# Separate SBUF tiles and semaphores for the last block's value loads in a raw Bass masked-attention kernel

A Trainium2 kernel in raw Bass, reviewed for correctness before it was run.

## The reference

~~~python
import numpy as np
import jax
import jax.numpy as jnp
def _softmax(x, axis=-1):
    return jax.nn.softmax(x, axis=axis)
def _gelu(x):
    return jax.nn.gelu(x, approximate=True)
def _silu(x):
    return jax.nn.silu(x)
def _sigmoid(x):
    return jax.nn.sigmoid(x)
def _layernorm(x, axis=-1, eps=1e-05):
    m = jnp.mean(x, axis=axis, keepdims=True)
    v = jnp.var(x, axis=axis, keepdims=True)
    return (x - m) / jnp.sqrt(v + eps)
def _scatter_add(tgt, idx, src, axis=0):
    return tgt.at[idx].add(src)
def _segment_sum(src, seg, n):
    return jax.ops.segment_sum(src, seg, n)
kernel_name = 'mk_rec_standalone_d1_rec_r8_fbc810'
def setup_inputs(seed: int=0):
    np.random.seed(seed)
    _w = jnp.asarray
    def _rec_inputs():
        import jax
        import jax.numpy as jnp
        _rk = jax.random.key(seed)
        r_target_key = -0.00154741 + 1.00114 * jax.random.normal(jax.random.fold_in(_rk, 1), (512, 64), jnp.float32)
        r_item_keys = -0.00010897 + 0.999902 * jax.random.normal(jax.random.fold_in(_rk, 2), (512, 200, 64), jnp.float32)
        r_item_values = 0.000157846 + 1.00013 * jax.random.normal(jax.random.fold_in(_rk, 3), (512, 200, 64), jnp.float32)
        r_mask = jax.random.randint(jax.random.fold_in(_rk, 4), (512, 200), 0, 2, jnp.int32)
        return (r_target_key, r_item_keys, r_item_values, r_mask)
    r_target_key, r_item_keys, r_item_values, r_mask = _rec_inputs()
    def _L0_rec_setup():
        import jax, jax.numpy as jnp
        import numpy as np
        B, L, D = (512, 200, 64)
        key = jax.random.key(seed)
        ks = jax.random.split(key, 7)
        target_key = jax.random.normal(ks[0], (B, D), dtype=jnp.float32)
        item_keys = jax.random.normal(ks[1], (B, L, D), dtype=jnp.float32)
        item_values = jax.random.normal(ks[2], (B, L, D), dtype=jnp.float32)
        mask = jax.random.randint(ks[3], (B, L), 0, 2, dtype=jnp.int32)
        scale = 1.0 / np.sqrt(D)
        W_target = jax.random.uniform(ks[4], (D, D), jnp.float32, -scale, scale)
        W_item = jax.random.uniform(ks[5], (D, D), jnp.float32, -scale, scale)
        W_value = jax.random.uniform(ks[6], (D, D), jnp.float32, -scale, scale)
        return {'target_key': target_key, 'item_keys': item_keys, 'item_values': item_values, 'mask': mask, 'W_target': W_target, 'W_item': W_item, 'W_value': W_value}
    _L0_rec_all = _L0_rec_setup()
    _L0_rec_in = {k: v for k, v in _L0_rec_all.items() if k in ('W_target', 'W_item', 'W_value')}
    del _L0_rec_all
    return {'r_target_key': r_target_key, 'r_item_keys': r_item_keys, 'r_item_values': r_item_values, 'r_mask': r_mask, 'L0_rec_W_target': _L0_rec_in['W_target'], 'L0_rec_W_item': _L0_rec_in['W_item'], 'L0_rec_W_value': _L0_rec_in['W_value']}
def reference(r_target_key, r_item_keys, r_item_values, r_mask, L0_rec_W_target, L0_rec_W_item, L0_rec_W_value):
    import jax
    import jax.numpy as jnp
    def _L0_rec_ref(target_key, item_keys, item_values, mask, W_target, W_item, W_value):
        import jax, jax.numpy as jnp
        import numpy as np
        B, L, D = (512, 200, 64)
        scaler = jnp.float32(D) ** 0.5
        q = target_key @ W_target.T
        k = jnp.einsum('bld,ed->ble', item_keys, W_item)
        v = jnp.einsum('bld,ed->ble', item_values, W_value)
        scores = jnp.einsum('bd,bld->bl', q, k) / scaler
        scores = scores + -100000000.0 * (1.0 - mask.astype(scores.dtype))
        w = jax.nn.softmax(scores, axis=1)
        return jnp.einsum('bl,bld->bd', w, v)
    y = _L0_rec_ref(r_target_key, r_item_keys, r_item_values, r_mask, L0_rec_W_target, L0_rec_W_item, L0_rec_W_value)
    return y
_drawn_inputs = setup_inputs
def setup_inputs(seed=0):
    import zlib
    import numpy as np
    out = dict(_drawn_inputs(seed))
    spreads = {}
    factors = {}
    for name, (base, spread) in spreads.items():
        noise = np.random.default_rng([zlib.crc32(name.encode()), seed]).standard_normal(out[name].shape)
        drawn = base * np.exp(spread * noise) if base else spread * noise
        out[name] = jnp.asarray(drawn.astype(out[name].dtype))
    for name, factor in factors.items():
        out[name] = (out[name] * factor).astype(out[name].dtype)
    return out
~~~

## The kernel before

This version passed the check below.

~~~python
from contextlib import ExitStack
import concourse.bass as bass
from concourse import mybir
ALU = mybir.AluOpType
ACT = mybir.ActivationFunctionType
F32 = mybir.dt.float32
AX_X = mybir.AxisListType.X
P = 128
GRP = 4
GU = P // GRP
NT = 2
QUADS = GU // 4
QUADS_T = QUADS // NT
OCT = 8
OCTS = GU // OCT
OCTS_T = OCTS // NT
PAIRS_T = GU // 2 // NT
FULL = 128
HALF = 64
EIGHTH = 8
REPS = P // EIGHTH
PITCH_Q = GU + 4
PITCH_O = GU + OCT
PITCH_OH = GU + 2 * OCT
PITCH_P = GU + 2
LATE = GU // NT
QUARTER = 32
MASKED = 1.0e8
ROUND = 16
def masked_attention_kernel(nc, first, keys, values_a, values_b, out):
    B, D = out.shape
    L = FULL + HALF + EIGHTH
    NBLK = B // P
    VB = 2 * D
    OB = OCT * D
    QB = 2 * L
    KCOLS = QUADS_T * GRP * QB
    W_TARGET = KCOLS
    W_ITEM = W_TARGET + D
    TARGETS = W_ITEM + D
    W_VALUE = TARGETS + B // 2
    MASK = W_VALUE + D
    FIRST = MASK + NBLK * L
    assert tuple(first.shape) == (P, FIRST)
    assert 2 * D == P and B == 4 * P
    A_HALF = OB
    A_FULL = A_HALF + GRP * OB
    A_COLS = A_FULL + OCTS_T * GRP * OB
    B_FULL = GRP * OB
    B_COLS = B_FULL + OCTS_T * GRP * OB
    CUTS = (0, 5, 7, PAIRS_T)
    out_blocks = out.rearrange("(n u) d -> n u d", u=P)
    with ExitStack() as ctx:
        def sb(name, shape, dt=F32):
            return ctx.enter_context(nc.sbuf_tensor(name, shape, dt))
        def psum(name, shape):
            return ctx.enter_context(nc.psum_tensor(name, shape, F32))
        def sem(name):
            return ctx.enter_context(nc.semaphore(name))
        key_room = sb("key_room", [P, KCOLS + FIRST])
        first_tile = key_room[:, KCOLS:]
        key_slot = (key_room[:, KCOLS:2 * KCOLS], key_room[:, 0:KCOLS])
        w_target = first_tile[:, W_TARGET:W_ITEM]
        w_item = first_tile[:, W_ITEM:TARGETS]
        targets = first_tile[:, TARGETS:W_VALUE]
        w_value_twice = first_tile[:, W_VALUE:MASK]
        mask = first_tile[:, MASK:FIRST].bitcast(mybir.dt.int32)
        value_a = sb("value_a", [P, A_COLS])
        value_b = sb("value_b", [P, B_COLS])
        w_both = sb("w_both", [P, 2 * D])
        mask_bias = sb("mask_bias", [P, NBLK, L])
        ident = sb("ident", [P, P])
        own_octet = sb("own_octet", [P, GRP, NT, OCTS_T, OCT])
        place_in_quad = sb("place_in_quad", [P, 4])
        in_pair = sb("in_pair", [P, 2])
        parity = sb("parity", [P, 2])
        in_octet = sb("in_octet", [P, OCT])
        sta_query = sb("sta_query", [P, GRP, QUADS, PITCH_Q])
        sta_full = sb("sta_full", [P, GRP, OCTS, PITCH_O])
        sta_half = sb("sta_half", [P, GRP, NT, PITCH_OH])
        sta_eighth = sb("sta_eighth", [P, P])
        late_full = sb("late_full", [P, GRP, LATE + PAIRS_T * PITCH_P])
        late_single = sb("late_single", [P, GRP, 2 * GU])
        w_value_other = sb("w_value_other", [P, D])
        second_biased = sb("second_biased", [P, L])
        biased = sb("biased", [P, L])
        neg_max = sb("neg_max", [P, 1])
        expd = sb("expd", [P, L])
        half_twice = sb("half_twice", [P, 2, HALF])
        eighth_again = sb("eighth_again", [P, REPS, EIGHTH])
        exp_sum = sb("exp_sum", [P, NBLK])
        inv_sum = sb("inv_sum", [P, NBLK])
        context_slots = sb("context_slots", [P, OCT, D])
        context = sb("context", [P, D])
        context_even = sb("context_even", [P, D])
        context_rest = sb("context_rest", [P, D])
        turned_rest = sb("turned_rest", [P, D])
        turned_single = sb("turned_single", [P, D])
        context_t = sb("context_t", [D, P])
        result = sb("result", [P, NBLK, D])
        ps_query = [psum(f"ps_query{h}", [P, B // 2]) for h in range(2)]
        ps_scores = psum("ps_scores", [P, 512])
        ps_turn_full = psum("ps_turn_full", [P, 512])
        ps_turn_rest = psum("ps_turn_rest", [P, 512])
        ps_context = psum("ps_context", [P, 512])
        ps_late = psum("ps_late", [P, 512])
        ps_small = psum("ps_small", [P, 512])
        ps_full_t = ps_turn_full[:, 0:P]
        ps_half_t = ps_turn_rest[:, 0:P]
        ps_eighth_t = ps_turn_rest[:, P:2 * P]
        ps_w_both = ps_small[:, 256:256 + 2 * D]
        ps_context_t = ps_small[:, 0:P]
        ps_single = ps_query[0][:, 0:D]
        ps_project = ps_small[:, P:P + D]
        s_key = [sem(f"s_key{s}") for s in range(NT)]
        s_octet_piece = [sem(f"s_octet_piece{k}") for k in range(OCTS_T)]
        s_value = [sem(f"s_value{s}") for s in range(NT)]
        s_value_piece = [sem(f"s_value_piece{c}") for c in range(len(CUTS))]
        s_key_used = sem("s_key_used")
        s_value_used = sem("s_value_used")
        s_fill = sem("s_fill")
        s_ident = sem("s_ident")
        s_own = sem("s_own")
        s_places = sem("s_places")
        s_query_zero = sem("s_query_zero")
        s_full_zero = sem("s_full_zero")
        s_half_zero = sem("s_half_zero")
        s_late_zero = sem("s_late_zero")
        s_both = sem("s_both")
        s_both_copied = sem("s_both_copied")
        s_query = sem("s_query")
        s_sta_query = sem("s_sta_query")
        s_mask_bias = sem("s_mask_bias")
        s_second = sem("s_second")
        s_biased = sem("s_biased")
        s_neg_max = sem("s_neg_max")
        s_exp = sem("s_exp")
        s_half_twice = sem("s_half_twice")
        s_eighth_again = sem("s_eighth_again")
        s_inv_sum = sem("s_inv_sum")
        s_turn_full = sem("s_turn_full")
        s_turn_rest = sem("s_turn_rest")
        s_sta_full = sem("s_sta_full")
        s_sta_rest = sem("s_sta_rest")
        s_late_done = sem("s_late_done")
        s_late_full = sem("s_late_full")
        s_slots = sem("s_slots")
        s_context = sem("s_context")
        s_late_single = sem("s_late_single")
        s_single_done = sem("s_single_done")
        s_other = sem("s_other")
        s_context_even = sem("s_context_even")
        s_context_rest = sem("s_context_rest")
        s_turned_rest = sem("s_turned_rest")
        s_turned_single = sem("s_turned_single")
        s_context_t = sem("s_context_t")
        s_context_t_copied = sem("s_context_t_copied")
        s_project = sem("s_project")
        s_result = sem("s_result")
        s_stored = sem("s_stored")
        block = ctx.enter_context(nc.Block())
        @block.sync
        def _(sp):
            def load_keys(n):
                for s in range(NT):
                    if n > 0:
                        sp.wait_ge(s_key_used, NT * (n - 1) + s + 1)
                    if n == 0 and s == 0:
                        sp.dma_start(first_tile, first).then_inc(s_key[s], 16)
                    else:
                        sp.dma_start(key_slot[s], keys[n * NT + s - 1]).then_inc(s_key[s], 16)
            def load_values_a(n):
                if n > 0:
                    sp.wait_ge(s_value_used, NT * (n - 1) + 1)
                if n < NBLK - 1:
                    sp.dma_start(value_a[:], values_a[n]).then_inc(s_value[0], 16)
                else:
                    for k in range(OCTS_T):
                        begin = A_FULL + k * GRP * OB
                        end = begin + GRP * OB
                        sp.dma_start(value_a[:, begin:end], values_a[n][:, begin:end]).then_inc(s_octet_piece[k], 16)
                    sp.dma_start(value_a[:, 0:A_FULL], values_a[n][:, 0:A_FULL]).then_inc(s_value[0], 16)
            def load_values_b(n):
                if n > 0:
                    sp.wait_ge(s_value_used, NT * n)
                if n < NBLK - 1:
                    sp.dma_start(value_b[:], values_b[n]).then_inc(s_value[1], 16)
                else:
                    begin = 0
                    for c, cut in enumerate(CUTS):
                        end = B_FULL + cut * GRP * VB
                        sp.dma_start(value_b[:, begin:end], values_b[n][:, begin:end]).then_inc(s_value_piece[c], 16)
                        begin = end
            for n in range(NBLK):
                load_keys(n)
                if n > 0:
                    load_values_b(n - 1)
                load_values_a(n)
            load_values_b(NBLK - 1)
        @block.gpsimd
        def _(pool):
            nc.gpsimd.memset(ident[:], 0.0).then_inc(s_fill, 1)
            pool.wait_ge(s_fill, 1)
            nc.gpsimd.affine_select(out=ident[:], in_=ident[:], compare_op=ALU.not_equal, fill=1.0, base=0,
                                    pattern=[[-1, P]], channel_multiplier=1).then_inc(s_ident, 1)
            nc.gpsimd.memset(sta_full[:], 0.0).then_inc(s_full_zero, 1)
            nc.gpsimd.memset(sta_half[:], 0.0).then_inc(s_half_zero, 1)
            nc.gpsimd.memset(own_octet[:], 1.0).then_inc(s_fill, 1)
            pool.wait_ge(s_fill, 2)
            def keep_rows(tile, columns, first_row, done):
                base, pattern = first_row
                nc.gpsimd.affine_select(out=columns, in_=columns, compare_op=ALU.is_ge, fill=0.0, base=-base,
                                        pattern=[[-step, count] for step, count in pattern],
                                        channel_multiplier=1).then_inc(s_fill, 1)
                pool.wait_ge(s_fill, done)
                nc.gpsimd.affine_select(out=columns, in_=columns, compare_op=ALU.is_ge, fill=0.0,
                                        base=base + EIGHTH - 1, pattern=[[step, count] for step, count in pattern],
                                        channel_multiplier=-1).then_inc(s_own, 1)
            octet_rows = [[OCTS_T * EIGHTH, GRP], [EIGHTH, OCTS_T], [0, OCT]]
            keep_rows(own_octet, own_octet[:, :, 0], (0, octet_rows), 3)
            keep_rows(own_octet, own_octet[:, :, 1], (HALF, octet_rows), 4)
            nc.gpsimd.memset(late_full[:], 0.0).then_inc(s_late_zero, 1)
            nc.gpsimd.memset(late_single[:], 0.0).then_inc(s_late_zero, 1)
            for n in range(NBLK):
                pool.wait_ge(s_exp, ROUND * (n + 1))
                if n > 0:
                    pool.wait_ge(s_turn_rest, n)
                nc.gpsimd.tensor_copy(half_twice[:], expd[:, FULL:FULL + HALF].unsqueeze(1).to_broadcast([P, 2, HALF])) \
                    .then_inc(s_half_twice, ROUND)
        @block.scalar
        def _(act):
            act.wait_ge(s_both, 2)
            nc.scalar.mul(w_both[:], ps_w_both, float(D) ** -0.5).then_inc(s_both_copied, 1)
            def place_odd_queries(n):
                if n == 0:
                    act.wait_ge(s_query_zero, 1)
                    act.wait_ge(s_query, 1)
                else:
                    act.wait_ge(s_query, 1)
                    act.wait_ge(s_key_used, NT * n)
                users = ps_query[n // 2][D:P, n % 2 * P:(n % 2 + 1) * P].rearrange("p (g i b e) -> p g i b e", g=GRP, b=2, e=2)
                nc.scalar.copy(sta_query[D:P, :, :, 1:4:2], users[:, :, :, :, 1]).then_inc(s_sta_query, ROUND // 2)
            def exponentials(n):
                act.wait_ge(s_neg_max, n + 1)
                if n > 0:
                    act.wait_ge(s_turn_full, n)
                    act.wait_ge(s_half_twice, ROUND * n)
                    act.wait_ge(s_eighth_again, ROUND * n)
                nc.scalar.activation(expd[:], biased[:], ACT.Exp, bias=neg_max[:, 0:1], scale=1.0,
                                     accum_out=exp_sum[:, n:n + 1]).then_inc(s_exp, ROUND)
            def place_full(n):
                if n == 0:
                    act.wait_ge(s_full_zero, 1)
                act.wait_ge(s_turn_full, n + 1)
                nc.scalar.copy(sta_full[:, :, :, 0:OCT], ps_full_t.rearrange("p (g o x) -> p g o x", g=GRP, x=OCT)) \
                    .then_inc(s_sta_full, ROUND)
            def place_late_full():
                act.wait_ge(s_late_zero, 2)
                nc.scalar.copy(
                    late_full[:, :, LATE:].rearrange("p g (i c) -> p g i c", c=PITCH_P)[:, :, :, 0:2],
                    ps_full_t.rearrange("p (g s i e) -> p g s i e", g=GRP, s=NT, e=2)[:, :, 1]).then_inc(s_late_full, 1)
                nc.scalar.copy(late_single[:, :, GU - 2::GU + 1],
                               ps_full_t.rearrange("p (g u) -> p g u", g=GRP)[:, :, GU - 2:GU]).then_inc(s_late_single, 1)
            def swap_value_weights():
                for q in range(P // QUARTER):
                    source = q + 1 - 2 * (q % 2)
                    nc.scalar.copy(w_value_other[q * QUARTER:(q + 1) * QUARTER, :],
                                   w_value_twice[source * QUARTER:(source + 1) * QUARTER, :]).then_inc(s_other, 1)
            def copy_context_t(n):
                act.wait_ge(s_context_t, n + 1)
                if n > 0:
                    act.wait_ge(s_project, n)
                nc.scalar.copy(context_t[:], ps_context_t[0:D, :]).then_inc(s_context_t_copied, ROUND)
            def finish(n):
                act.wait_ge(s_project, n + 1)
                act.wait_ge(s_inv_sum, n + 1)
                nc.scalar.activation(result[:, n, :], ps_project, ACT.Copy, scale=inv_sum[:, n:n + 1]) \
                    .then_inc(s_result, 1)
                act.wait_ge(s_result, n + 1)
                act.dma_start(out_blocks[n], result[:, n, :]).then_inc(s_stored, 16)
            place_odd_queries(0)
            swap_value_weights()
            for n in range(NBLK):
                exponentials(n)
                if n < NBLK - 1:
                    place_odd_queries(n + 1)
                place_full(n)
                if n == NBLK - 1:
                    place_late_full()
                if n > 0:
                    copy_context_t(n - 1)
                    finish(n - 1)
            finish(NBLK - 1)
            act.wait_ge(s_stored, 16 * NBLK)
        @block.vector
        def _(dve):
            nc.vector.memset(sta_query[:], 0.0).then_inc(s_query_zero, 1)
            dve.wait_ge(s_ident, 1)
            nc.vector.tensor_reduce(place_in_quad[:], ident[:].rearrange("p (q c) -> p c q", c=4), AX_X, ALU.add) \
                .then_inc(s_places, 1)
            nc.vector.tensor_reduce(in_octet[:], ident[:].rearrange("p (o x) -> p x o", x=OCT), AX_X, ALU.add) \
                .then_inc(s_places, 1)
            dve.wait_ge(s_places, 2)
            nc.vector.tensor_reduce(in_pair[:], place_in_quad[:].rearrange("p (b e) -> p b e", e=2), AX_X, ALU.add) \
                .then_inc(s_places, 1)
            nc.vector.tensor_reduce(parity[:], place_in_quad[:].rearrange("p (b e) -> p e b", e=2), AX_X, ALU.add) \
                .then_inc(s_places, 1)
            def place_even_queries(n):
                if n == 0:
                    dve.wait_ge(s_query_zero, 1)
                    dve.wait_ge(s_query, 1)
                else:
                    dve.wait_ge(s_query, 1)
                    dve.wait_ge(s_key_used, NT * n)
                users = ps_query[n // 2][0:D, n % 2 * P:(n % 2 + 1) * P].rearrange("p (g i b e) -> p g i b e", g=GRP, b=2, e=2)
                nc.vector.tensor_copy(sta_query[0:D, :, :, 0:4:2], users[:, :, :, :, 0]).then_inc(s_sta_query, ROUND // 2)
            def shift(n):
                dve.wait_ge(s_key_used, NT * (n + 1))
                if n == 0:
                    dve.wait_ge(s_mask_bias, 1)
                    dve.wait_ge(s_places, 4)
                else:
                    dve.wait_ge(s_exp, ROUND * n)
                nc.vector.scalar_tensor_tensor(second_biased[:], ps_scores[:, L:2 * L], in_pair[:, 1:2],
                                               mask_bias[:, n, :], ALU.mult, ALU.add).then_inc(s_second, 1)
                dve.wait_ge(s_second, n + 1)
                nc.vector.scalar_tensor_tensor(biased[:], ps_scores[:, 0:L], in_pair[:, 0:1],
                                               second_biased[:], ALU.mult, ALU.add).then_inc(s_biased, 1)
                dve.wait_ge(s_biased, n + 1)
                nc.vector.tensor_reduce(neg_max[:], biased[:], AX_X, ALU.max, negate=True).then_inc(s_neg_max, 1)
            def repeat_eighth(n):
                dve.wait_ge(s_exp, ROUND * (n + 1))
                if n > 0:
                    dve.wait_ge(s_turn_rest, n)
                nc.vector.tensor_copy(eighth_again[:],
                                      expd[:, FULL + HALF:L].unsqueeze(1).to_broadcast([P, REPS, EIGHTH])) \
                    .then_inc(s_eighth_again, ROUND)
            def place_rest(n):
                if n == 0:
                    dve.wait_ge(s_half_zero, 1)
                    dve.wait_ge(s_own, 2)
                dve.wait_ge(s_turn_rest, n + 1)
                halves = ps_half_t.rearrange("p (g s o x) -> p g s o x", g=GRP, s=NT, x=OCT)
                nc.vector.tensor_copy(sta_half[0:HALF, :, :, 0:OCT], halves[0:HALF, :, :, 0]) \
                    .then_inc(s_sta_rest, ROUND // 4)
                nc.vector.tensor_copy(sta_half[HALF:P, :, :, OCT:2 * OCT], halves[HALF:P, :, :, 1]) \
                    .then_inc(s_sta_rest, ROUND // 4)
                nc.vector.tensor_tensor(sta_eighth[:], ps_eighth_t, own_octet[:].rearrange("p g s o x -> p (g s o x)"),
                                        ALU.mult).then_inc(s_sta_rest, ROUND // 2)
            def invert_sum(n):
                dve.wait_ge(s_exp, ROUND * (n + 1))
                nc.vector.reciprocal(inv_sum[:, n:n + 1], exp_sum[:, n:n + 1]).then_inc(s_inv_sum, 1)
            def take_context(n):
                dve.wait_ge(s_value_used, NT * (n + 1))
                if n > 0:
                    dve.wait_ge(s_context, ROUND * n)
                    dve.wait_ge(s_context_t, n)
                nc.vector.tensor_tensor(context_slots[:], ps_context[:].rearrange("p (x d) -> p x d", x=OCT),
                                        in_octet[:].unsqueeze(2).to_broadcast([P, OCT, D]), ALU.mult) \
                    .then_inc(s_slots, 1)
                dve.wait_ge(s_slots, n + 1)
                nc.vector.tensor_reduce(context[:], context_slots[:].rearrange("p x d -> p d x"), AX_X, ALU.add) \
                    .then_inc(s_context, ROUND)
            def add_pairs():
                dve.wait_ge(s_context, ROUND * NBLK)
                dve.wait_ge(s_late_done, 1)
                nc.vector.scalar_tensor_tensor(context_even[:], ps_late[:, 0:D], parity[:, 0:1], context[:],
                                               ALU.mult, ALU.add).then_inc(s_context_even, 1)
                dve.wait_ge(s_context_even, 1)
                nc.vector.scalar_tensor_tensor(context_rest[:], ps_late[:, D:2 * D], parity[:, 1:2], context_even[:],
                                               ALU.mult, ALU.add).then_inc(s_context_rest, 1)
            def turn_blocks():
                dve.wait_ge(s_context_rest, 1)
                nc.vector.transpose(turned_rest[:], context_rest[:]).then_inc(s_turned_rest, 1)
                dve.wait_ge(s_single_done, 1)
                nc.vector.transpose(turned_single[:], ps_single).then_inc(s_turned_single, 1)
            place_even_queries(0)
            dve.wait_ge(s_key[0], 16)
            nc.vector.tensor_scalar(mask_bias[:].rearrange("p n l -> p (n l)"), mask, -1.0, MASKED, ALU.add, ALU.mult).then_inc(s_mask_bias, 1)
            for n in range(NBLK):
                shift(n)
                repeat_eighth(n)
                invert_sum(n)
                if n < NBLK - 1:
                    place_even_queries(n + 1)
                if n > 0:
                    take_context(n - 1)
                place_rest(n)
            take_context(NBLK - 1)
            add_pairs()
            turn_blocks()
        @block.tensor
        def _(pe):
            pe.wait_ge(s_key[0], 16)
            for h in range(2):
                rows = slice(h * D, (h + 1) * D)
                nc.tensor.matmul(ps_w_both[rows, :], w_target[rows, :],
                                 w_item[rows, :].unsqueeze(1).to_broadcast([D, 2, D]),
                                 start=True, stop=True).then_inc(s_both, 1)
            pe.wait_ge(s_both_copied, 1)
            for h in range(2):
                rows = slice(h * D, (h + 1) * D)
                last = nc.tensor.matmul(ps_query[h][:], w_both[rows, :], targets[rows, :], start=True, stop=True)
            last.then_inc(s_query, 1)
            def window(sta, g, i):
                return sta[:, g].rearrange("p i c -> p (i c)")[:, i * GU:(i + 1) * GU]
            def score(done):
                for s in range(NT):
                    pe.wait_ge(s_key[s], done)
                    if s == 0:
                        pe.wait_ge(s_sta_query, done)
                    for k in range(QUADS_T):
                        for g in range(GRP):
                            c = (k * GRP + g) * QB
                            last = nc.tensor.matmul(
                                ps_scores[g * GU:(g + 1) * GU, 0:QB], window(sta_query, g, s * QUADS_T + k),
                                key_slot[s][:, c:c + QB], start=s == 0 and k == 0,
                                stop=s == NT - 1 and k == QUADS_T - 1)
                    last.then_inc(s_key_used, 1)
            def turn_weights(done):
                pe.wait_ge(s_exp, done)
                nc.tensor.transpose(ps_full_t, expd[:, 0:FULL], ident[:]).then_inc(s_turn_full, 1)
                pe.wait_ge(s_half_twice, done)
                nc.tensor.transpose(ps_half_t, half_twice[:].rearrange("p r l -> p (r l)"), ident[:])
                pe.wait_ge(s_eighth_again, done)
                nc.tensor.transpose(ps_eighth_t, eighth_again[:].rearrange("p r l -> p (r l)"), ident[:]) \
                    .then_inc(s_turn_rest, 1)
            def weigh_octets(k):
                for g in range(GRP):
                    c = A_FULL + (k * GRP + g) * OB
                    nc.tensor.matmul(ps_context[g * GU:(g + 1) * GU, :], window(sta_full, g, k),
                                     value_a[:, c:c + OB], start=k == 0, stop=False)
            def weigh_a_rest(done):
                pe.wait_ge(s_sta_rest, done)
                nc.tensor.matmul(ps_context[:], sta_eighth[:], value_a[:, 0:OB], start=False, stop=False)
                for g in range(GRP):
                    c = A_HALF + g * OB
                    last = nc.tensor.matmul(ps_context[g * GU:(g + 1) * GU, :], window(sta_half, g, 0),
                                            value_a[:, c:c + OB], start=False, stop=False)
                last.then_inc(s_value_used, 1)
            def weigh_a(done):
                pe.wait_ge(s_value[0], done)
                pe.wait_ge(s_sta_full, done)
                for k in range(OCTS_T):
                    weigh_octets(k)
                weigh_a_rest(done)
            def weigh_octet_pieces():
                pe.wait_ge(s_slots, NBLK - 1)
                pe.wait_ge(s_sta_full, ROUND * NBLK)
                for k in range(OCTS_T):
                    pe.wait_ge(s_octet_piece[k], 16)
                    weigh_octets(k)
            def weigh_b(done):
                pe.wait_ge(s_value[1], done)
                for g in range(GRP):
                    c = g * OB
                    nc.tensor.matmul(ps_context[g * GU:(g + 1) * GU, :], window(sta_half, g, 1),
                                     value_b[:, c:c + OB], start=False, stop=False)
                for k in range(OCTS_T):
                    for g in range(GRP):
                        c = B_FULL + (k * GRP + g) * OB
                        last = nc.tensor.matmul(ps_context[g * GU:(g + 1) * GU, :], window(sta_full, g, OCTS_T + k),
                                                value_b[:, c:c + OB], start=False, stop=k == OCTS_T - 1)
                last.then_inc(s_value_used, 1)
            def turn_context(done):
                pe.wait_ge(s_ident, 1)
                pe.wait_ge(s_context, done)
                nc.tensor.transpose(ps_context_t[0:D, :], context[:], ident[:]).then_inc(s_context_t, 1)
            def project(done):
                pe.wait_ge(s_context_t_copied, done)
                nc.tensor.matmul(ps_project, context_t[:], w_value_twice[0:D, :], start=True, stop=True) \
                    .then_inc(s_project, 1)
            def weigh_late():
                pe.wait_ge(s_value_piece[0], 16)
                for g in range(GRP):
                    c = g * OB
                    last = nc.tensor.matmul(ps_context[g * GU:(g + 1) * GU, :], window(sta_half, g, 1),
                                            value_b[:, c:c + OB], start=False, stop=True)
                last.then_inc(s_value_used, 1)
                pe.wait_ge(s_late_full, 1)
                for k in range(PAIRS_T - 1):
                    if k in CUTS:
                        pe.wait_ge(s_value_piece[CUTS.index(k) + 1], 16)
                    for g in range(GRP):
                        c = B_FULL + (k * GRP + g) * VB
                        last = nc.tensor.matmul(ps_late[g * GU:(g + 1) * GU, 0:VB], late_full[:, g, k * GU:(k + 1) * GU],
                                                value_b[:, c:c + VB], start=k == 0, stop=k == PAIRS_T - 2)
                last.then_inc(s_late_done, 1)
            def weigh_singles():
                pe.wait_ge(s_late_single, 1)
                pe.wait_ge(s_value_piece[len(CUTS) - 1], 16)
                for e in range(2):
                    for g in range(GRP):
                        c = B_FULL + ((PAIRS_T - 1) * GRP + g) * VB + e * D
                        last = nc.tensor.matmul(ps_single[g * GU:(g + 1) * GU, :], late_single[:, g, e * GU:(e + 1) * GU],
                                                value_b[:, c:c + D], start=e == 0, stop=e == 1)
                last.then_inc(s_single_done, 1)
            def project_blocks(turned, start):
                for b in range(D // QUARTER):
                    for q in range(P // QUARTER):
                        rows = slice(q * QUARTER, (q + 1) * QUARTER)
                        weights = w_value_twice if b == q % 2 else w_value_other
                        last = nc.tensor.matmul(ps_project[rows, :], turned[rows, b * QUARTER:(b + 1) * QUARTER],
                                                weights[rows, :], start=start and b == 0,
                                                stop=not start and b == D // QUARTER - 1)
                return last
            def project_last():
                pe.wait_ge(s_result, NBLK - 1)
                pe.wait_ge(s_other, P // QUARTER)
                pe.wait_ge(s_turned_rest, 1)
                project_blocks(turned_rest, True)
                pe.wait_ge(s_turned_single, 1)
                project_blocks(turned_single, False).then_inc(s_project, 1)
            before_register = pe.alloc_register("before")
            pe.reg_mov(before_register, 0)
            with nc.Fori(ROUND, ROUND * (NBLK + 1), ROUND, engines=[mybir.EngineType.PE]) as done:
                before = pe.snap(before_register)
                score(done)
                with pe.If(done > ROUND):
                    weigh_b(before)
                turn_weights(done)
                with pe.If(done < ROUND * NBLK):
                    with pe.If(done > ROUND):
                        turn_context(before)
                        project(before)
                    weigh_a(done)
                pe.reg_add(before_register, before_register, ROUND)
            weigh_octet_pieces()
            turn_context(ROUND * (NBLK - 1))
            project(ROUND * (NBLK - 1))
            pe.wait_ge(s_value[0], 16 * NBLK)
            weigh_a_rest(ROUND * NBLK)
            weigh_late()
            weigh_singles()
            project_last()
def kernel(**inputs):
    import numpy as np
    import concourse.bacc as bacc
    from concourse.bass_utils import run_bass_kernel_spmd
    target, mask = np.asarray(inputs["r_target_key"]), np.asarray(inputs["r_mask"])
    B, L = mask.shape
    D = target.shape[1]
    NBLK = B // P
    tiles = NBLK * NT
    k = np.asarray(inputs["r_item_keys"]).reshape(NBLK, GRP, NT, QUADS_T, 2, 2, L, D)
    k = k.transpose(0, 2, 5, 7, 3, 1, 4, 6).reshape(tiles, P, QUADS_T * GRP * 2 * L)
    v = np.asarray(inputs["r_item_values"]).reshape(NBLK, GRP, NT, OCTS_T, OCT, L, D)
    full = v[..., 0:FULL, :].transpose(0, 2, 5, 3, 1, 4, 6).reshape(NBLK, NT, FULL, OCTS_T * GRP * OCT * D)
    half = v[..., FULL:FULL + HALF, :].transpose(0, 2, 3, 5, 1, 4, 6).reshape(NBLK, NT, P, GRP * OCT * D)
    eighth = v[..., FULL + HALF:L, :].transpose(0, 2, 1, 3, 5, 4, 6).reshape(NBLK, NT, HALF, OCT * D)
    late = v[NBLK - 1, :, 1].reshape(GRP, PAIRS_T, 2, L, D)
    late_full = late[..., 0:FULL, :].transpose(3, 1, 0, 2, 4).reshape(FULL, PAIRS_T * GRP * 2 * D)
    eighth = eighth.reshape(NBLK, P, OCT * D)
    full_b = full[:, 1].copy()
    full_b[NBLK - 1] = late_full
    values_b = np.concatenate([half[:, 1], full_b], axis=2)
    halves = np.split(np.asarray(target).T, 2, axis=1)
    small = np.concatenate([
        np.concatenate([inputs["L0_rec_W_target"], inputs["L0_rec_W_item"], half_targets,
                        np.asarray(inputs["L0_rec_W_value"]).T], axis=1) for half_targets in halves], axis=0)
    mask_rows = np.ascontiguousarray(mask.reshape(NBLK, P, L).transpose(1, 0, 2).reshape(P, NBLK * L))
    small = np.concatenate([small, mask_rows.view(np.float32)], axis=1)
    arrays = {
        "first": np.concatenate([k[0], small], axis=1),
        "keys": k[1:],
        "values_a": np.concatenate([eighth, half[:, 0], full[:, 0]], axis=2),
        "values_b": values_b,
    }
    arrays = {name: np.ascontiguousarray(a) for name, a in arrays.items()}
    nc = bacc.Bacc("TRN2", target_bir_lowering=False, num_devices=1)
    args = [nc.dram_tensor(name, a.shape, mybir.dt.from_np(a.dtype), kind="ExternalInput").ap()
            for name, a in arrays.items()]
    out = nc.dram_tensor("out", target.shape, F32, kind="ExternalOutput").ap()
    masked_attention_kernel(nc, *args, out)
    r = run_bass_kernel_spmd(nc, [arrays], core_ids=[0])
    return r.results[0]["out"]
~~~

## The change

The last block's values get their own SBUF tiles, `last_a` and `last_b`, instead of reusing `value_a` and `value_b`. The sync engine can then issue those seven loads without waiting for TensorE to finish with the previous block's values, which shortens the tail. Each piece has its own completion semaphore, and the octet and rest matmul helpers take the tile as an argument so that the loop and the tail share them.

~~~diff
--- before.py
+++ after.py
@@ -66,8 +66,10 @@
         w_value_twice = first_tile[:, W_VALUE:MASK]
         mask = first_tile[:, MASK:FIRST].bitcast(mybir.dt.int32)
         value_a = sb("value_a", [P, A_COLS])
         value_b = sb("value_b", [P, B_COLS])
+        last_a = sb("last_a", [P, A_COLS])
+        last_b = sb("last_b", [P, B_COLS])
         w_both = sb("w_both", [P, 2 * D])
         mask_bias = sb("mask_bias", [P, NBLK, L])
         ident = sb("ident", [P, P])
         own_octet = sb("own_octet", [P, GRP, NT, OCTS_T, OCT])
@@ -112,9 +114,9 @@
         ps_context_t = ps_small[:, 0:P]
         ps_single = ps_query[0][:, 0:D]
         ps_project = ps_small[:, P:P + D]
         s_key = [sem(f"s_key{s}") for s in range(NT)]
-        s_octet_piece = [sem(f"s_octet_piece{k}") for k in range(OCTS_T)]
+        s_last_a = [sem(f"s_last_a{k}") for k in range(OCTS_T + 1)]
         s_value = [sem(f"s_value{s}") for s in range(NT)]
         s_value_piece = [sem(f"s_value_piece{c}") for c in range(len(CUTS))]
         s_key_used = sem("s_key_used")
         s_value_used = sem("s_value_used")
@@ -169,28 +171,28 @@
                         sp.dma_start(first_tile, first).then_inc(s_key[s], 16)
                     else:
                         sp.dma_start(key_slot[s], keys[n * NT + s - 1]).then_inc(s_key[s], 16)
             def load_values_a(n):
-                if n > 0:
-                    sp.wait_ge(s_value_used, NT * (n - 1) + 1)
                 if n < NBLK - 1:
+                    if n > 0:
+                        sp.wait_ge(s_value_used, NT * (n - 1) + 1)
                     sp.dma_start(value_a[:], values_a[n]).then_inc(s_value[0], 16)
                 else:
                     for k in range(OCTS_T):
                         begin = A_FULL + k * GRP * OB
                         end = begin + GRP * OB
-                        sp.dma_start(value_a[:, begin:end], values_a[n][:, begin:end]).then_inc(s_octet_piece[k], 16)
-                    sp.dma_start(value_a[:, 0:A_FULL], values_a[n][:, 0:A_FULL]).then_inc(s_value[0], 16)
+                        sp.dma_start(last_a[:, begin:end], values_a[n][:, begin:end]).then_inc(s_last_a[k], 16)
+                    sp.dma_start(last_a[:, 0:A_FULL], values_a[n][:, 0:A_FULL]).then_inc(s_last_a[OCTS_T], 16)
             def load_values_b(n):
-                if n > 0:
-                    sp.wait_ge(s_value_used, NT * n)
                 if n < NBLK - 1:
+                    if n > 0:
+                        sp.wait_ge(s_value_used, NT * n)
                     sp.dma_start(value_b[:], values_b[n]).then_inc(s_value[1], 16)
                 else:
                     begin = 0
                     for c, cut in enumerate(CUTS):
                         end = B_FULL + cut * GRP * VB
-                        sp.dma_start(value_b[:, begin:end], values_b[n][:, begin:end]).then_inc(s_value_piece[c], 16)
+                        sp.dma_start(last_b[:, begin:end], values_b[n][:, begin:end]).then_inc(s_value_piece[c], 16)
                         begin = end
             for n in range(NBLK):
                 load_keys(n)
                 if n > 0:
@@ -424,33 +426,33 @@
                 nc.tensor.transpose(ps_half_t, half_twice[:].rearrange("p r l -> p (r l)"), ident[:])
                 pe.wait_ge(s_eighth_again, done)
                 nc.tensor.transpose(ps_eighth_t, eighth_again[:].rearrange("p r l -> p (r l)"), ident[:]) \
                     .then_inc(s_turn_rest, 1)
-            def weigh_octets(k):
+            def weigh_octets(tile, k):
                 for g in range(GRP):
                     c = A_FULL + (k * GRP + g) * OB
                     nc.tensor.matmul(ps_context[g * GU:(g + 1) * GU, :], window(sta_full, g, k),
-                                     value_a[:, c:c + OB], start=k == 0, stop=False)
-            def weigh_a_rest(done):
+                                     tile[:, c:c + OB], start=k == 0, stop=False)
+            def weigh_a_rest(tile, done):
                 pe.wait_ge(s_sta_rest, done)
-                nc.tensor.matmul(ps_context[:], sta_eighth[:], value_a[:, 0:OB], start=False, stop=False)
+                nc.tensor.matmul(ps_context[:], sta_eighth[:], tile[:, 0:OB], start=False, stop=False)
                 for g in range(GRP):
                     c = A_HALF + g * OB
                     last = nc.tensor.matmul(ps_context[g * GU:(g + 1) * GU, :], window(sta_half, g, 0),
-                                            value_a[:, c:c + OB], start=False, stop=False)
+                                            tile[:, c:c + OB], start=False, stop=False)
                 last.then_inc(s_value_used, 1)
             def weigh_a(done):
                 pe.wait_ge(s_value[0], done)
                 pe.wait_ge(s_sta_full, done)
                 for k in range(OCTS_T):
-                    weigh_octets(k)
-                weigh_a_rest(done)
+                    weigh_octets(value_a, k)
+                weigh_a_rest(value_a, done)
             def weigh_octet_pieces():
                 pe.wait_ge(s_slots, NBLK - 1)
                 pe.wait_ge(s_sta_full, ROUND * NBLK)
                 for k in range(OCTS_T):
-                    pe.wait_ge(s_octet_piece[k], 16)
-                    weigh_octets(k)
+                    pe.wait_ge(s_last_a[k], 16)
+                    weigh_octets(last_a, k)
             def weigh_b(done):
                 pe.wait_ge(s_value[1], done)
                 for g in range(GRP):
                     c = g * OB
@@ -474,27 +476,27 @@
                 pe.wait_ge(s_value_piece[0], 16)
                 for g in range(GRP):
                     c = g * OB
                     last = nc.tensor.matmul(ps_context[g * GU:(g + 1) * GU, :], window(sta_half, g, 1),
-                                            value_b[:, c:c + OB], start=False, stop=True)
+                                            last_b[:, c:c + OB], start=False, stop=True)
                 last.then_inc(s_value_used, 1)
                 pe.wait_ge(s_late_full, 1)
                 for k in range(PAIRS_T - 1):
                     if k in CUTS:
                         pe.wait_ge(s_value_piece[CUTS.index(k) + 1], 16)
                     for g in range(GRP):
                         c = B_FULL + (k * GRP + g) * VB
                         last = nc.tensor.matmul(ps_late[g * GU:(g + 1) * GU, 0:VB], late_full[:, g, k * GU:(k + 1) * GU],
-                                                value_b[:, c:c + VB], start=k == 0, stop=k == PAIRS_T - 2)
+                                                last_b[:, c:c + VB], start=k == 0, stop=k == PAIRS_T - 2)
                 last.then_inc(s_late_done, 1)
             def weigh_singles():
                 pe.wait_ge(s_late_single, 1)
                 pe.wait_ge(s_value_piece[len(CUTS) - 1], 16)
                 for e in range(2):
                     for g in range(GRP):
                         c = B_FULL + ((PAIRS_T - 1) * GRP + g) * VB + e * D
                         last = nc.tensor.matmul(ps_single[g * GU:(g + 1) * GU, :], late_single[:, g, e * GU:(e + 1) * GU],
-                                                value_b[:, c:c + D], start=e == 0, stop=e == 1)
+                                                last_b[:, c:c + D], start=e == 0, stop=e == 1)
                 last.then_inc(s_single_done, 1)
             def project_blocks(turned, start):
                 for b in range(D // QUARTER):
                     for q in range(P // QUARTER):
@@ -527,10 +529,10 @@
                 pe.reg_add(before_register, before_register, ROUND)
             weigh_octet_pieces()
             turn_context(ROUND * (NBLK - 1))
             project(ROUND * (NBLK - 1))
-            pe.wait_ge(s_value[0], 16 * NBLK)
-            weigh_a_rest(ROUND * NBLK)
+            pe.wait_ge(s_last_a[OCTS_T], 16)
+            weigh_a_rest(last_a, ROUND * NBLK)
             weigh_late()
             weigh_singles()
             project_last()
 def kernel(**inputs):
~~~

## The check

The check is the build for the chip, then a run in the instruction-level simulator with its race detector on. The run must end, and the outputs must be finite and agree with the reference within bounds. The ways it can end:

A. it passes
B. a data race: two accesses to the same memory (SBUF, PSUM or DRAM) that nothing orders, a PSUM bank conflict among them
C. a semaphore race: a wait that different increments can meet, or an increment or clear that is not ordered with a wait and can change what the wait sees
D. deadlock or hang: instructions wait on each other for ever, whether the build finds the cycle, the simulator stops, or the run times out
E. NaN or inf turns up in an output or on the way
F. wrong values: finite, but they differ from the reference by more than the check allows
G. a read of memory that was never written or still holds another tile's data, or an access out of bounds
H. the build refuses the kernel: no space, an operand or instruction that the hardware rules do not allow, or a check of the builder such as low-precision accumulation
I. the chip stops the program with an error

## The review, before the run

**Space.** This is the first risk, because two large tiles are new.
- `key_room` is 14048 fp32, or 56192 bytes per partition.
- `A_COLS` = 6656 gives 26624 bytes twice. `B_COLS` = 6144 gives 24576 bytes twice.
- The smaller tiles add about 28 KB, led by `sta_query` and `late_full` at 4608 each and `mask_bias` at 3200.
- The total is near 187000 bytes. The Trainium skill's SBUF page gives about 208 KiB usable on trn2, and even 192 KiB would hold it.
- PSUM is unchanged at eight banks. One more semaphore is added, to fewer than 70.

**Dropped waits.** For n = 3, `load_values_a` and `load_values_b` no longer wait on `s_value_used`. Those waits protected `value_a` and `value_b` from being overwritten. The destinations are now `last_a` and `last_b`, which nothing else writes and nothing reads earlier, so no write-after-read hazard remains. Both tiles live in the same `ExitStack` as the rest and alias nothing.

**Ordering lost through the waits.** The old DMA completions carried only TensorE's own progress (`s_key_used`, `s_value_used`) back to TensorE. The tail still takes its cross-engine order directly:
- `pe.wait_ge(s_slots, NBLK - 1)` comes before `ps_context` is restarted.
- `s_sta_full` and `s_sta_rest` at 64 come before the stationaries are read.
- `s_late_full` and `s_late_single` guard the late tiles.
- `s_result` at 3 comes before `ps_project` is rewritten.

**Reads of the new tiles.**
- `last_a` octet k covers `A_FULL + k*2048` for 2048 columns and is guarded by `s_last_a[k]`.
- Columns 0:2560 are guarded by `pe.wait_ge(s_last_a[OCTS_T], 16)`, and index 2 exists in a list of three. Together these cover all 6656 columns.
- `last_b` pieces end at 2048, 4608, 5632 and 6144. Piece 0 guards the half rows. k = 0 waits for piece 1 and k = 5 for piece 2. The singles (pair 7) wait for the last piece. Every read lies in a landed piece.

**Semaphore counts.**
- `s_value[0]` gets 16 for n = 0, 1, 2. `weigh_a(done)` waits for 16, 32, 48 and is skipped at 64. The former wait for 64 is gone, so no wait is left short.
- `s_value[1]` reaches 48. `weigh_b(before)` waits for 16, 32, 48.
- Each `s_last_a` and `s_value_piece` semaphore has one DMA and a wait for the full 16, so no partial completions mix.
- Reloads on the shared `s_value` semaphores stay serialized. The load for n = 2 needs `s_value_used` ≥ 3, after the wait for 32 was met.
- `s_value_used` gets two per block, the tail included (`weigh_a_rest`, then `weigh_late`). It reaches 8, which `take_context(3)` waits for.

**Deadlock.** SP at n = 3 waits for `s_key_used` 5 and 6, then `s_value_used` 4. The latter comes from `weigh_b(32)` in the trip with done = 48, whose inputs SP issued at n = 2. The last seven loads then issue freely. No wait depends on a later SP instruction.

**Stale names.** `s_octet_piece` had three uses and all are replaced. Both callers of `weigh_octets` and of `weigh_a_rest` pass the tile. `weigh_b` still reads `value_b`, correctly, because it serves only blocks 0 to 2. `weigh_late` and `weigh_singles` both read `last_b`.

**PSUM.** The `start` flags are unchanged: k = 0 opens each quadrant, and the eighth and half matmuls accumulate. `ps_late` and `ps_single` keep their banks and guards.

**Numerics.** Layouts, products and accumulation order are the same as in the passing version.

**Least trusted place.** This is the removal of the SP waits, since an order could have travelled through them. The tail's waits above show that none did. The larger number of DMAs in flight (at most about ten, with long rows) is far from the descriptor limit.

Chances: A 95%, B 1.5%, C 0.5%, D 0.5%, E 0.3%, F 0.7%, G 0.5%, H 0.8%, I 0.2%.

Forecast: A

## The result

The version passed the check. It also gave the right result on a Trainium2 chip.

## An earlier try

An earlier version of this change failed with a semaphore race:

~~~text
SemaphoreRace: PE (I-397) waits for semaphore $104 s_value0 >= 48, which can be met by SP (I-69) (incremented it to 48) and also by SP (I-78) (incremented it to 64): on hardware the wait may pass after either.
~~~

From that version to this one:

~~~diff
--- before.py
+++ after.py
@@ -115,7 +115,7 @@
         ps_single = ps_query[0][:, 0:D]
         ps_project = ps_small[:, P:P + D]
         s_key = [sem(f"s_key{s}") for s in range(NT)]
-        s_octet_piece = [sem(f"s_octet_piece{k}") for k in range(OCTS_T)]
+        s_last_a = [sem(f"s_last_a{k}") for k in range(OCTS_T + 1)]
         s_value = [sem(f"s_value{s}") for s in range(NT)]
         s_value_piece = [sem(f"s_value_piece{c}") for c in range(len(CUTS))]
         s_key_used = sem("s_key_used")
@@ -180,8 +180,8 @@
                     for k in range(OCTS_T):
                         begin = A_FULL + k * GRP * OB
                         end = begin + GRP * OB
-                        sp.dma_start(last_a[:, begin:end], values_a[n][:, begin:end]).then_inc(s_octet_piece[k], 16)
-                    sp.dma_start(last_a[:, 0:A_FULL], values_a[n][:, 0:A_FULL]).then_inc(s_value[0], 16)
+                        sp.dma_start(last_a[:, begin:end], values_a[n][:, begin:end]).then_inc(s_last_a[k], 16)
+                    sp.dma_start(last_a[:, 0:A_FULL], values_a[n][:, 0:A_FULL]).then_inc(s_last_a[OCTS_T], 16)
             def load_values_b(n):
                 if n < NBLK - 1:
                     if n > 0:
@@ -450,7 +450,7 @@
                 pe.wait_ge(s_slots, NBLK - 1)
                 pe.wait_ge(s_sta_full, ROUND * NBLK)
                 for k in range(OCTS_T):
-                    pe.wait_ge(s_octet_piece[k], 16)
+                    pe.wait_ge(s_last_a[k], 16)
                     weigh_octets(last_a, k)
             def weigh_b(done):
                 pe.wait_ge(s_value[1], done)
@@ -530,7 +530,7 @@
             weigh_octet_pieces()
             turn_context(ROUND * (NBLK - 1))
             project(ROUND * (NBLK - 1))
-            pe.wait_ge(s_value[0], 16 * NBLK)
+            pe.wait_ge(s_last_a[OCTS_T], 16)
             weigh_a_rest(last_a, ROUND * NBLK)
             weigh_late()
             weigh_singles()
~~~

## Why

The change removes two waits from SP for the last block. Both kept a tile from being overwritten, and the one before the A loads also kept the increments of one semaphore apart from an earlier wait. Both jobs must be covered.

**Memory.** The old `sp.wait_ge(s_value_used, NT * (n - 1) + 1)` and `sp.wait_ge(s_value_used, NT * n)` protected `value_a` and `value_b`. For n = 3 the destinations are now `last_a` and `last_b`. Only those seven DMAs write them, and only the tail reads them. A tail reader left on `value_b`, for instance `weigh_singles`, would have read block 2's data (not run).

**The count on `s_value[0]`.** The earlier try decides this point. It already had the separate tiles and had dropped the waits, but the last DMA still ended in `.then_inc(s_value[0], 16)`. That is the fourth increment of 16, so it brings the count to 64. The only wait for 48 is `pe.wait_ge(s_value[0], done)` in `weigh_a`, in the trip with done = 48.

In code order, SP at n = 3 waits for `s_key_used` 5 and 6 and for `s_value_used` 4, then issues the last loads. On PE in that trip, `score` brings `s_key_used` to 6 and `weigh_b(before)` brings `s_value_used` to 4. Both come before `weigh_a` waits for 48. SP could therefore issue the fourth load before PE had passed that wait. The message names exactly these two increments: "incremented it to 48" and "incremented it to 64".

In the version before the change the same DMA came after `s_value_used` 5. The last matmul of `weigh_a_rest` in that same trip raises it to 5, so the wait for 48 had already passed. The shared semaphore was safe only because of the wait that the tile reuse required.

**The repair.** The last DMA now ends in `.then_inc(s_last_a[OCTS_T], 16)`, and the tail waits with `pe.wait_ge(s_last_a[OCTS_T], 16)`. `s_value[0]` stops at 48. Its remaining loads stay apart: n = 1 needs `s_value_used` 1 and n = 2 needs 3, each raised after the preceding wait on `s_value[0]`. The rename of `s_octet_piece` to `s_last_a` does not alter the order; the extra entry does.

**`s_value[1]`.** The earlier try's message does not mention it, and the code shows why it was safe. The last block's four B pieces already used `s_value_piece[c]`, so removing their wait put no new increment on a semaphore that a loop trip waits on.

**Readers of the new tiles.** Octet k waits for `s_last_a[k]`, and columns 0 to 2559 wait for the third entry. In `last_b`, the half rows wait for piece 0, k = 0 waits for piece 1, k = 5 for piece 2 and the singles for piece 3. The pieces end at columns 2048, 4608, 5632 and 6144, so every read falls in a piece that has landed.

**PSUM and space.** The tail still waits on `s_slots` for 3 before `start=k == 0` reopens `ps_context`. The build accepted the two tiles, 26624 and 24576 bytes per partition.

**Not settled.** No timing is shown, so whether the tail became shorter is open. No chip run of the earlier try is shown, so whether the race would have corrupted a result there is unknown.

## On a chip

On silicon each engine that a DMA uses posts its own part of the 16 and loads in flight on one semaphore can fill each other's count (the Trainium skill, "DMA: Bandwidth & Descriptors"). Here each last-block value load has its own semaphore (the code), and the chip run gave the right result.

## The review in hindsight

The forecast was right. The deciding step is under semaphore counts: "`s_value[0]` gets 16 for n = 0, 1, 2", together with "Reloads on the shared `s_value` semaphores stay serialized" and its check that the load for n = 2 follows the wait for 32. The first of these separates this version from the earlier try, in which the load for n = 3 added a fourth increment that nothing held back until the wait for 48 had passed.

One step is incomplete. Under "Dropped waits" the review says "Those waits protected `value_a` and `value_b` from being overwritten", which leaves out a second job of the A wait. The wait on `s_value_used` for 5 also held the last A load's increment of `s_value[0]` back until PE had passed its wait for 48. The later section on lost ordering looks at cross-engine data in the tail and does not name this either. The review treats the missing wait for 64 as a matter of counts and does not tie the missing fourth increment to the removal of the SP wait. The closing choice of "least trusted place" pointed at the right area.

## What to carry to other kernels

When a wait is removed because a buffer is no longer reused, check also which semaphore the freed DMA increments. If an earlier wait on that semaphore may still be pending and the DMA's increment can fill its count in place of a load that the wait counts, the DMA needs a semaphore of its own or another wait that holds it back; the earlier try's report shows the race that otherwise results. For each wait, list the increments that can be issued before it passes: a total that comes out right at the end does not make the intermediate thresholds safe. The Trainium skill's DMA page gives the same rule: one semaphore per slot in flight.
